# A change to a kernel

A Trainium2 kernel in Tile. Each change is traced through the code before it is run; then its result is given, and at the end why.

## The inputs

From the reference program:

~~~python
kernel_name = 'mk_gnn_preln_d1_gnn_r8_1a2732'
def setup_inputs(seed: int=0):
    np.random.seed(seed)
    _w = jnp.asarray
    def _rec_inputs():
        import jax
        import jax.numpy as jnp
        _gk = jax.random.key(seed)
        x = -0.0001394 + 0.9999 * jax.random.normal(jax.random.fold_in(_gk, 1), (6250, 768), jnp.float32)
        src = jax.random.randint(jax.random.fold_in(_gk, 2), (100000,), 0, 6250, jnp.int32)
        dst = jax.random.randint(jax.random.fold_in(_gk, 3), (100000,), 0, 6250, jnp.int32)
        _o = jnp.argsort(dst, stable=True)
        src = src[_o]
        dst = dst[_o]
        return (x, src, dst)
    x, src, dst = _rec_inputs()
    def _L0_gnn_setup():
        import jax, jax.numpy as jnp
        import numpy as np
        N = 6250
        E = 200000
        IN_DIM = 768
        HID = 256
        OUT_DIM = 768
        HEADS = 4
        NEG_SLOPE = 0.2
        def gat_conv(x, src, dst, W, a_src, a_dst, bias, heads):
            n = x.shape[0]
            h = (x @ W).reshape(n, heads, -1)
            alpha_s = (h * a_src[None]).sum(-1)
            alpha_d = (h * a_dst[None]).sum(-1)
            e = jax.nn.leaky_relu(alpha_s[src] + alpha_d[dst], NEG_SLOPE)
            m = jax.ops.segment_max(e, dst, num_segments=n)
            e = jnp.exp(e - m[dst])
            denom = jax.ops.segment_sum(e, dst, num_segments=n)
            alpha = e / (denom[dst] + 1e-16)
            out = jax.ops.segment_sum(h[src] * alpha[:, :, None], dst, num_segments=n)
            return out.reshape(n, -1) + bias
        key = jax.random.key(seed)
        ks = jax.random.split(key, 12)
        C1 = HID // HEADS
        x = jax.random.normal(ks[0], (N, IN_DIM), dtype=jnp.float32)
        edge_index = jax.random.randint(ks[1], (2, E), 0, N, dtype=jnp.int64)
        sc = lambda f: 1.0 / np.sqrt(f)
        W1 = jax.random.normal(ks[2], (IN_DIM, HEADS * C1), jnp.float32) * sc(IN_DIM)
        a_src1 = jax.random.normal(ks[3], (HEADS, C1), jnp.float32) * sc(C1)
        a_dst1 = jax.random.normal(ks[4], (HEADS, C1), jnp.float32) * sc(C1)
        b1 = jnp.zeros((HEADS * C1,), jnp.float32)
        W2 = jax.random.normal(ks[5], (HID, HID), jnp.float32) * sc(HID)
        a_src2 = jax.random.normal(ks[6], (1, HID), jnp.float32) * sc(HID)
        a_dst2 = jax.random.normal(ks[7], (1, HID), jnp.float32) * sc(HID)
        b2 = jnp.zeros((HID,), jnp.float32)
        Wm1 = jax.random.normal(ks[8], (HID, HID), jnp.float32) * sc(HID)
        bm1 = jnp.zeros((HID,), jnp.float32)
        Wm2 = jax.random.normal(ks[9], (HID, OUT_DIM), jnp.float32) * sc(HID)
        bm2 = jnp.zeros((OUT_DIM,), jnp.float32)
        return {'x': x, 'edge_index': edge_index, 'W1': W1, 'a_src1': a_src1, 'a_dst1': a_dst1, 'b1': b1, 'W2': W2, 'a_src2': a_src2, 'a_dst2': a_dst2, 'b2': b2, 'Wm1': Wm1, 'bm1': bm1, 'Wm2': Wm2, 'bm2': bm2}
    _L0_gnn_all = _L0_gnn_setup()
    _L0_gnn_in = {k: v for k, v in _L0_gnn_all.items() if k in ('W1', 'a_src1', 'a_dst1', 'b1', 'W2', 'a_src2', 'a_dst2', 'b2', 'Wm1', 'bm1', 'Wm2', 'bm2')}
    del _L0_gnn_all
    return {'x': x, 'src': src, 'dst': dst, 'L0_gnn_W1': _L0_gnn_in['W1'], 'L0_gnn_a_src1': _L0_gnn_in['a_src1'], 'L0_gnn_a_dst1': _L0_gnn_in['a_dst1'], 'L0_gnn_b1': _L0_gnn_in['b1'], 'L0_gnn_W2': _L0_gnn_in['W2'], 'L0_gnn_a_src2': _L0_gnn_in['a_src2'], 'L0_gnn_a_dst2': _L0_gnn_in['a_dst2'], 'L0_gnn_b2': _L0_gnn_in['b2'], 'L0_gnn_Wm1': _L0_gnn_in['Wm1'], 'L0_gnn_bm1': _L0_gnn_in['bm1'], 'L0_gnn_Wm2': _L0_gnn_in['Wm2'], 'L0_gnn_bm2': _L0_gnn_in['bm2']}
~~~

## The kernel

This version passes the check below. Parts that the changes do not touch are left out, as marked.

~~~python
from contextlib import ExitStack
from types import SimpleNamespace
import concourse.bass as bass
import concourse.tile as tile
from concourse import mybir
from concourse.bass import ds
from concourse.masks import make_identity
from concourse._compat import with_exitstack
F32 = mybir.dt.float32
BF16 = mybir.dt.bfloat16
I32 = mybir.dt.int32
AF = mybir.ActivationFunctionType
ALU = mybir.AluOpType
AX = mybir.AxisListType
P = 128
# ... lines 16 to 23 left out
NT = -(-N // P)
NQ = 4 * NT
TPG = 4
NG = NQ
# ... lines 28 to 36 left out
TPC = 8
# ... lines 38 to 41 left out
SOON_AT = {2 * g + 1: i for i, g in enumerate(SOON_GROUP)}
# ... lines 43 to 48 left out
NEXT_AT = {2 * g + 1: i for i, g in enumerate(NEXT_GROUP)}
# ... lines 50 to 52 left out
STEPS_AT = {t: [8 * t + 19 + k for k in (1, 2, 5, 8, 11, 14)] for t in range(NT - 2)}
# ... lines 54 to 79 left out
):
# ... lines 81 to 83 left out
    def pool(name, bufs, **kw):
        return ctx.enter_context(tc.tile_pool(name=name, bufs=bufs, **kw))
# ... lines 86 to 88 left out
    ps = edges_stack.enter_context(tc.tile_pool(name="ps", bufs=2, space=bass.MemoryType.PSUM))
# ... lines 90 to 92 left out
    ident = const.tile([P, P], F32, name="ident")
    make_identity(nc, ident)
# ... lines 95 to 109 left out
    both_ps = ps.tile([P, 4 * P], F32, name="iota_ps", bufs=1)
# ... lines 111 to 114 left out
    own_ps = part_ps(4 * P - at_ps[0])
# ... lines 116 to 139 left out
    for layer, H in heads.items():
        table[layer] = dram.tile([NT * P, TW[layer]], F32, name=f"table{layer}")
        sd[layer] = const.tile([P, NT, 2 * H], F32, name=f"sd{layer}")
    def with_scores(ps, wp, W, WT, A, K, H, name):
# ... lines 144 to 146 left out
        scores_in(ps, w, *loaded, K, H)
# ... lines 148 to 154 left out
    def scores_in(ps, w, wt, a, K, H, tag="e", bufs=None):
        nc.vector.tensor_copy(w[:, :, HID:], scores(ps, wt, a, K, H, tag, bufs))
    def scores(ps, wt, a, K, H, tag, bufs):
        p = ps.tile([P, K, 2 * H], F32, name="aps", tag=tag, **({"bufs": bufs} if bufs else {}))
# ... lines 159 to 163 left out
    def in_parts(eng, parts, f, a, b):
        eng.tensor_copy(parts[0], f)
        eng.tensor_sub(a, f, parts[0])
        eng.tensor_copy(parts[1], a)
        eng.tensor_sub(b, a, parts[1])
        eng.tensor_copy(parts[2], b)
# ... lines 170 to 184 left out
    def edge_places(ones):
        dst_i = ones.tile([P, NET], I32, name="dst_i")
        dri = ones.tile([NCH, CH], I32, name="dri")
        for to, of in ((src_i, src_cols), (dst_i, dst_cols), (dri, dst_rows)):
            nc.sync.dma_start(to, of)
            for _ in range(4):
# ... lines 191 to 200 left out
        for _ in range(13):
            yield
        drm = ones.tile([NCH, CH], BF16, name="drm")
        nc.scalar.activation(dst_f, dst_i, AF.Copy)
        yield
        for d, to in ((dst_i, dcol), (dri, drm)):
            nc.vector.tensor_scalar(d, d, PAD_DST | P - 1, None, ALU.bitwise_and)
            yield
            nc.scalar.activation(to, d, AF.Copy)
# ... lines 210 to 219 left out
    gp = edges_stack.enter_context(tc.tile_pool(name="gathered", bufs=AHEAD + 2))
# ... lines 221 to 226 left out
        return gp.tile([P, TPG, max(TW.values())], F32, name="G")[:, :, :TW[layer]]
    def pair_in(layer):
        if half_free[layer]:
            return half_free[layer].pop()
        G = rows_in(layer)
# ... lines 232 to 243 left out
    def soon_places(k):
        step, n = TPG * (SOON_GROUP[2] - SOON_GROUP[0]), len(SOON[k::2])
        assert all(b - a == step // TPG for a, b in zip(SOON_GROUP, SOON_GROUP[2:]))
        first = 2 * soon_pair[k]
        of = src_i[:, first:first + step * n].rearrange("p (n s) -> p n s", s=step)[:, :, :2]
        ok = soon_ok[:, k, :n]
        nc.vector.tensor_tensor(ok, of, soon_end[:, k, :n].unsqueeze(2).to_broadcast([P, n, 2]), ALU.is_lt)
        nc.vector.tensor_tensor(soon_i[:, k, :n], of, ok, ALU.mult)
# ... lines 252 to 259 left out
    def soon_away(held):
        for i in list(soon_G)[:max(len(soon_G) - held, 0)]:
            nc.sync.dma_start(soon_d[i], soon_G.pop(i).rearrange("p t c -> p (t c)"))
# ... lines 263 to 277 left out
    def present(pool, ok):
        d = pool.tile([P, P], F32, name="present", bufs=2)
        nc.scalar.activation(d, ident, AF.Copy, scale=ok)
        return d
    def soon_missing(pool, G, k):
        if 0 <= k < 2 * len(SOON):
            i, t = divmod(k, 2)
            there, hit = SOON[i], soon_hit.pop(k)
            assert not any(T in renewed for T in range(there, NT))
            d = present(pool, soon_ok[:, i % 2, i // 2, t:t + 1])
            soon_p[k] = ps.tile([P, NW[1]], F32, name="missing1", tag="n")
# ... lines 289 to 292 left out
    def soon_whole(G, k):
        if 0 <= k < 2 * len(SOON):
            i, t = divmod(k, 2)
            nc.scalar.activation(G[soon_pair[i] // 2][:, 2 + t, :NW[1]], soon_p.pop(k), AF.Copy)
# ... lines 297 to 301 left out
    def next_places(i):
        of = src_i[:, 2 * next_pair[i]:2 * next_pair[i] + 2]
        nc.vector.tensor_scalar(next_ok[:, i], of, float(NEXT[i] * P), None, ALU.is_lt)
        nc.vector.tensor_tensor(next_i[:, i], of, next_ok[:, i], ALU.mult)
# ... lines 306 to 312 left out
    def next_away():
        for i in range(len(NEXT)):
            nc.sync.dma_start(next_d[i], next_G.pop(i))
# ... lines 316 to 327 left out
    def next_missing(pool, G, i, t):
        there, hit = NEXT[i], next_hit.pop((i, t))
        d = present(pool, next_ok[:, i, t:t + 1])
        next_p[i, t] = ps.tile([P, NW[2]], F32, name="missing2", tag="n")
# ... lines 332 to 335 left out
    def next_whole(G, i, t):
        nc.scalar.activation(G[next_pair[i] // 2][:, 2 + t, :NW[2]], next_p.pop((i, t)), AF.Copy)
    def next_steps(g, pool, G):
        for i, at in enumerate(NEXT_GROUP):
            if g == at - 10:
                next_sources(pool, i)
            for t in range(2):
                first = at - 6 + 4 * t
# ... lines 344 to 350 left out
    with tc.tile_pool(name="w1p", bufs=1) as wp, tc.tile_pool(name="x1", bufs=6) as xp, \
            tc.tile_pool(name="wk1", bufs=3) as wk, tc.tile_pool(name="once", bufs=1) as ones:
        xs, xTs, means, cents, rs = {}, {}, {}, {}, {}
        def fetch_x(i):
            xs[i], _ = load_x(xp, i)
# ... lines 356 to 360 left out
        def moments(i):
            xt = xs[i] if i in TURNED else xs.pop(i)
# ... lines 363 to 372 left out
        def spread_means(i):
            mv, rstd = means[i]
            if i in TURNED:
                c = wk.tile([P, KI, P], F32, name="cent", bufs=2)
                nc.vector.tensor_scalar(c.rearrange("p k n -> p (k n)"), xs.pop(i), mv[:, 0:1], 0.0,
                                        ALU.subtract, ALU.max)
                half = KI // 2
                turned = [ps.tile([P, half, P], F32, name="x_ps", tag=tag, bufs=1)
                          for tag in ("factors", "parts")]
                for k in range(KI):
                    nc.tensor.transpose(turned[k // half][:, k % half], c[:, k], ident)
                means[i] = turned, rstd
                return
            m_ps = ps.tile([P, P], F32, name="mean_ps", tag="n")
            nc.tensor.transpose(m_ps, mv[:, 0:1].to_broadcast([P, P]), ident)
            means[i] = m_ps, rstd
        def centre(i):
            m_ps, rstd = means.pop(i)
            if i in TURNED:
                r = wk.tile([P, KI, P], F32, name="r", bufs=2)
                for k, half in enumerate(m_ps):
                    n = half.shape[1]
                    nc.scalar.activation(r[:, k * n:k * n + n], half, AF.Copy)
# ... lines 396 to 398 left out
            nc.vector.tensor_sub(c, xTs.pop(i), m_ps.unsqueeze(1).to_broadcast([P, KI, P]))
# ... lines 400 to 402 left out
        def features1(i):
            r, rstd = rs.pop(i)
            h_ps = ps.tile([P, HID + 8], F32, name="h_ps", tag="o", bufs=3)
# ... lines 406 to 411 left out
        def keep1(i, h_ps, rstd):
            row = kept[i]
            nc.scalar.activation(heads_row(row)[:, :, :HID // 4],
                                 h_ps[:, :HID].rearrange("p (h c) -> p h c", h=4), AF.Copy, scale=rstd)
            if i >= BARE:
                nc.scalar.activation(sd[1][:, i], h_ps[:, HID:], AF.Copy, scale=rstd)
                powers(row[:, RW[1]:RW[1] + 4], row[:, RW[1] + 4:NW[1]], sd[1][:, i, :4])
        def halve(of, a1b):
            ha = wk.tile([P, 8, HID // 4], F32, name="ha", bufs=2)
            nc.gpsimd.tensor_tensor(ha.rearrange("p (k h) c -> p k h c", k=2),
                                    of.unsqueeze(1).to_broadcast([P, 2, 4, HID // 4]), a1b, ALU.mult)
            for n in (HID // 8, HID // 16):
                hb = wk.tile([P, 8, n], F32, name=f"ha{n}", bufs=2 if n > 16 else 6)
                nc.gpsimd.tensor_tensor(hb, ha[:, :, :n], ha[:, :, n:], ALU.add)
                ha = hb
            return ha
        def scores1(i):
            nc.vector.tensor_reduce(sd[1][:, i], halves.pop(i), AX.X, ALU.add)
# ... lines 430 to 435 left out
        warm_ps = ps.tile([P, 4 * P], F32, name="warm_ps", tag="o", bufs=3)
        def warm(n):
            for _ in range(n):
# ... lines 439 to 451 left out
        def spread_a1():
            p = ps.tile([P, 4 * P], F32, name="a1_ps", tag="o", bufs=3)
            for k in range(4):
                nc.tensor.transpose(p[:, k * P:(k + 1) * P], a1c[:, k:k + 1].to_broadcast([P, P]), ident)
# ... lines 456 to 462 left out
        for i in range(NT):
            h = features1(i)
            if i == 0:
                a1_ps = spread_a1()
                centre(1)
                nc.scalar.activation(a1b.rearrange("p k h c -> p (k h c)"), a1_ps, AF.Copy)
                score_w = [halve(w1[:, k, :HID].rearrange("p (h c) -> p h c", h=4), a1b) for k in range(KI)]
                moments(2)
            elif i == 1:
# ... lines 472 to 491 left out
            if 3 <= i < 3 + KI // 2:
                for k in range(2 * i - 6, 2 * i - 4):
                    nc.vector.tensor_reduce(w1[:, k, HID:], score_w[k], AX.X, ALU.add)
# ... lines 495 to 510 left out
                nc.gpsimd.memset(row[:, NW[1]:], 0.0)
    def prepare(wk, layer, H):
        win = wk.tile([P, NG + 4, 3 * H if layer == 1 else 1], BF16 if layer == 1 else F32, name="win")
        own = wk.tile([P, NT, H], F32, name="own")
        with tc.tile_pool(name=f"prep{layer}", bufs=1) as tmp:
            return prepared(tmp, layer, H, win, own)
    def prepared(wk, layer, H, win, own):
        s, d = sd[layer][:, :, :H], sd[layer][:, :, H:]
        rho = wk.tile([P, NT, H], F32, name="rho")
        nc.scalar.activation(rho, d, AF.Exp, scale=SLOPE - 1.0)
        if layer == 1:
            parts = wk.tile([P, NT, H, 3], BF16, name="parts")
            nc.vector.tensor_copy(parts[:, :, :, 0], rho)
            r1 = wk.tile([P, NT, H], F32, name="r1")
            nc.vector.tensor_sub(r1, rho, parts[:, :, :, 0])
            nc.vector.tensor_copy(parts[:, :, :, 1], r1)
            r2 = wk.tile([P, NT, H], F32, name="r2")
            nc.vector.tensor_sub(r2, r1, parts[:, :, :, 1])
            nc.vector.tensor_copy(parts[:, :, :, 2], r2)
            pv = parts.rearrange("p n h k -> p n (h k)").unsqueeze(2)
        else:
            pv = rho.unsqueeze(2)
        for q in range(4):
            r = slice(32 * q, 32 * q + 32)
            to = win[r, q:q + NG].rearrange("p (n j) k -> p n j k", j=4)
            of = pv[r].to_broadcast([32, NT, 4, win.shape[2]])
            if q % 2:
                nc.scalar.activation(to, of, AF.Copy)
            else:
                nc.vector.tensor_copy(to, of)
        nc.vector.memset(win[64:96, 0:2], 0.0)
        nc.vector.memset(win[96:128, 0:3], 0.0)
        nc.vector.memset(win[0:32, NG:NG + 4], 0.0)
        e1 = wk.tile([P, NT, H], F32, name="e1")
        nc.scalar.activation(e1, s, AF.Exp)
        e2 = wk.tile([P, NT, H], F32, name="e2")
        nc.scalar.activation(e2, s, AF.Exp, scale=SLOPE)
        v = wk.tile([P, NT, H], F32, name="v")
        nc.vector.tensor_mul(v, e2, rho)
        nc.vector.tensor_max(own, v, e1)
        nc.vector.tensor_reduce(flags[:, layer - 1:layer], sd[layer].rearrange("p n k -> p (n k)"),
                                AX.X, ALU.max, apply_absolute_value=True)
        return SimpleNamespace(win=win, own=own)
    drow, mask = {}, {}
    at_end = []
    def rest(n):
        k = 0
        while k < (1 if at_end else n):
            k += 1
            yield 1
    def fetch_rows(r):
        n = min(2, NT - 2 * r) * 16 * P
        if n > 0:
            drow[r] = layer1.rows.tile([P, 32 * P], BF16, name="drow")
            nc.sync.dma_start(drow[r][:, :n], bcast(dmod_d, n, r * 32 * P))
    def layer_edges(layer, H, node, pre, matched, pre_pool):
        C = HID // H
        with tc.tile_pool(name=f"eg{layer}", bufs=6) as eg, \
                tc.tile_pool(name=f"hw{layer}", bufs=4 if layer == 1 else 11) as hwp, \
                tc.tile_pool(name=f"sum{layer}", bufs=4) as sums, \
                tc.tile_pool(name=f"sm{layer}", bufs=4) as sm:
# ... lines 572 to 581 stand in the diff
                          for tag in ("factors", "parts")]
            def tiles(g):
                return range(max(TPG * g, FIRST) - TPG * g, min(TPG * g + TPG, LAST) - TPG * g)
            def gather(g):
                if not 0 <= g < NG:
                    return
                at, back = (SOON_AT, soon_back) if layer == 1 else (NEXT_AT, next_back)
                G[g] = rows_in(layer)
                for t in tiles(g):
                    k = TPG * g + t
                    if k // 2 in at:
                        if t % 2 == 0:
                            back(at[k // 2], G[g][:, t:t + 2])
                        continue
                    n = min(P, LEAD + E - k * P)
                    if n < P:
                        nc.vector.memset(G[g][:, t], 0.0)
                    nc.gpsimd.indirect_dma_start(
                        out=G[g][:n, t], out_offset=None, in_=table[layer],
                        in_offset=bass.IndirectOffsetOnAxis(ap=src_i[:n, k:k + 1], axis=0))
            def both(u):
                return tiles(2 * u)[0], TPG + tiles(2 * u + 1)[-1] + 1
            def make_mask(u):
                if layer == 2 or not 0 <= u < NU:
                    return
                a, b = (t * P for t in both(u))
                mask[u] = layer1.masks.tile([P, 8 * P], BF16, name="mask")
                at = u % 4 * 8 * P
                nc.scalar.activation(mask[u][:, a:b], drow[u // 4][:, at + a:at + b], AF.Abs,
                                     bias=less_p)
                nc.scalar.activation(mask[u][:, a:b], mask[u][:, a:b], AF.Relu, bias=ones_c, scale=-1.0)
            def make_hot(g):
                if not 0 <= g < NG:
                    return
                T = tiles(g)
                k, n = TPG * g + T[0], len(T)
                hot[g] = (eg if layer == 1 else hwp).tile([P, TPG, P], F32, name="hot")
                nc.vector.tensor_tensor(
                    hot[g][:, T[0]:T[0] + n], iota_ps.unsqueeze(1).to_broadcast([P, n, P]),
                    dcol[:, k:k + n].unsqueeze(2).to_broadcast([P, n, P]), ALU.is_equal)
            def ranges(t):
                for u in (2 * t, 2 * t + 1):
                    a, b = both(u)
                    yield u, u % 2 * 8, a, b
            def meet(t):
                if t >= NT:
                    return
                if layer == 2:
                    for u in (2 * t, 2 * t + 1):
# ... lines 631 to 658 stand in the diff
                    return
                n, u = of.stop - of.start, g // 2
                Gg = G[g][:, of]
                if layer == 1:
                    e1, e2 = Gg[:, :, RW[1]:RW[1] + 4], Gg[:, :, RW[1] + 4:NW[1]]
                    at = TPG * (g % 4) + first
                    rho, v, w = (e_ps[g // 4][:, at:at + n, k * H:(k + 1) * H] for k in range(3))
                    nc.vector.tensor_mul(v, e2, rho)
                    nc.vector.tensor_max(w, v, e1)
                    hw = hwp.tile([P, TPG, H, C + 1], F32, name="hw")
                    nc.vector.tensor_mul(
                        hw[:, of], Gg[:, :, :RW[1]].rearrange("p t (h c) -> p t h c", h=H),
                        w.unsqueeze(3).to_broadcast([P, n, H, C + 1]))
                else:
                    row, e1, e2 = rho_ps[u // 2 % 2][:, u % 2], Gg[:, :, HID:HID + 1], Gg[:, :, HID + 2:NW[2]]
                    if one_by_one:
                        for k in range(of.start, of.stop):
                            nc.vector.tensor_scalar(u_ps[:, k % 2], row, e2[:, k - first],
                                                    e1[:, k - first], ALU.mult, ALU.max)
                            nc.vector.tensor_mul(hot[g][:, k], hot[g][:, k], u_ps[:, k % 2])
                    else:
                        for k in range(of.start, of.stop, 2):
                            m = min(2, of.stop - k)
                            a, b = e1[:, k - first:k - first + m], e2[:, k - first:k - first + m]
                            nc.vector.tensor_mul(u_ps[:, :m], row.unsqueeze(1).to_broadcast([P, m, P]),
                                                 b.to_broadcast([P, m, P]))
                            nc.vector.tensor_max(u_ps[:, :m], u_ps[:, :m], a.to_broadcast([P, m, P]))
                            nc.vector.tensor_mul(hot[g][:, k:k + m], hot[g][:, k:k + m], u_ps[:, :m])
                if u not in o_ps:
                    o_ps[u] = ps.tile([P, RW[layer]], F32, name="o_ps", tag="o", bufs=3)
                for k in range(of.start, of.stop):
                    r = (hw[:, k].rearrange("p h c -> p (h c)") if layer == 1 else
                         Gg[:, k - first, :RW[2]])
                    nc.tensor.matmul(o_ps[u], hot[g][:, k], r, start=(g % 2 == 0 and k == 0),
                                     stop=(g % 2 == 1 and k == tiles(g)[-1]))
            def pair(g, p):
                if g >= NG - 3:
                    group(g, 2 * p, 2, g == NG - 1)
                elif p == 1:
                    group(g, 0, TPG)
            done, run, late, begun = {}, {}, [], {}
            def take_sum(u):
                acc = sums.tile([P, RW[layer]], F32, name="acc")
                if u == 0:
                    nc.vector.tensor_copy(acc, o_ps.pop(u))
                else:
                    nc.vector.scalar_tensor_tensor(acc, run[0], keep[:, u % 2:u % 2 + 1],
                                                   o_ps.pop(u), ALU.mult, ALU.add)
                for Q in (2 * u - 1, 2 * u):
                    t, q = divmod(Q, 4)
                    if not 0 <= t < NT - 1:
                        continue
                    if q == 0:
                        done[t] = sums.tile([P, RW[layer]], F32, name="sum", bufs=3)
                    r = slice(32 * q, 32 * q + 32)
                    nc.scalar.activation(done[t][r], acc[r], AF.Copy)
                    if q == 3:
                        late.append(node.steps(t, done.pop(t)))
                        begun[late[-1]] = t
                run[0] = acc
                return acc
            def carry_over(acc):
                nc.vector.memset(acc[96:], 0.0)
                run[0] = node.whole(NT - 1, acc)
            def gather_up(u):
                if u == NU - 1:
                    late.append(node.steps(NT - 1, None, run[0], o_ps.pop(u)))
                    return
                acc = take_sum(u)
                if u == NU - 2:
                    carry_over(acc)
            def advance(g, half=0):
                if layer == 2:
                    for step in list(late):
                        at = STEPS_AT[begun[step]]
                        while at and at[0] <= 2 * g + half:
                            at.pop(0)
                            next(step, 0)
                        if not at:
                            late.remove(step)
                    return
                for _ in range(2 if NG - 4 <= g < NG - 2 else 1):
                    for step in list(late):
                        if next(step, 0) == 0:
                            late.remove(step)
            if layer == 1:
                fetch_rows(0)
# ... lines 746 to 752 stand in the diff
            make_hot(0)
            for g in range(AHEAD):
                gather(g)
            gathered = AHEAD
            matched()
# ... lines 758 to 766 stand in the diff
                g = h // 2
                if h % 2 == 0:
                    return None
                if g % 2 and 5 <= g < NG - 6:
                    return (g - 5) // 2
                return {NG - 6: NU - 5, NG - 5: NU - 4, NG - 3: NU - 3}.get(g)
            def last_pairs():
                idle_ps = ps.tile([P, 4 * P], F32, name="idle_ps", tag="o", bufs=3)
                def stay_warm(n):
                    for _ in range(n):
                        nc.tensor.matmul(idle_ps, idle[:, :P], idle, start=True, stop=True)
                acc = take_sum(NU - 2)
                before, = late
                stay_warm(8)
                pair(NG - 2, 0)
                next(before)
                carry_over(acc)
                next(before)
                stay_warm(2)
                next(before)
                pair(NG - 2, 1)
                next(before)
                pair(NG - 1, 0)
                pair(NG - 1, 1)
                next(before)
                last = node.steps(NT - 1, None, run[0], o_ps.pop(NU - 1))
                for of in (last, last, before, last, before, before, last):
                    next(of, 0)
                late.clear()
            hot_at, made = {}, 1
            for g in range(NG):
                lead = 1 + (max(0, min(6, (g - NG + 25) // 3)) if layer == 2 else g >= NG - 4)
                hot_at[g] = range(made, min(NG, g + 1 + lead))
                made = hot_at[g].stop
            for g in range(NG):
                t, j = divmod(g, 4)
                if layer == 2 and g >= NG - 2:
                    if g == NG - 2:
                        last_pairs()
                    continue
                if g == NG - 2:
                    at_end.append(g)
                while gathered < min(NG, g + 1 + min(AHEAD, max(4, SHORT - g), max(2, SHORT + 19 - g))):
                    gather(gathered)
                    gathered += 1
                pair(g, 0)
                if g == NG - 1:
                    pair(g, 1)
                if g == NG - 2:
                    gather_up(NU - 2)
                advance(g)
                if taken_up(2 * g) is not None:
                    gather_up(taken_up(2 * g))
                for h in hot_at.get(g, ()):
# ... lines 821 to 841 stand in the diff
                            if g == hits_at + 3 + (k % 2 == 0):
                                soon_whole(G, k)
                            if g == hits_at:
                                soon_hits(pre_pool, k)
                            if g == hits_at + 1 + (k % 2 == 0):
                                soon_missing(pre_pool, G, k)
                        if g == at - 13:
                            soon_sources(pre_pool, i)
                else:
                    next_steps(g, pre_pool, G)
                if layer == 1 and 100 <= g < 100 + len(NEXT):
                    next_places(g - 100)
                if g < NG - 1:
                    pair(g, 1)
# ... lines 856 to 865 stand in the diff
            if layer == 1:
                gather_up(NU - 1)
                advance(NG)
            while late:
                advance(NG)
            at_end.clear()
    def turn(o, p):
        for j in range(KH):
            nc.tensor.transpose(p[:, j], o[:, j * P:(j + 1) * P], ident)
    def straighten(wk, layer, p):
        rT = wk.tile([P, KH, P], F32, name="rT")
        for j in range(KH):
            nc.scalar.activation(rT[:, j], p[:, j], AF.Relu, bias=bT[layer][:, j:j + 1])
        return rT
    with tc.tile_pool(name="w2p", bufs=1) as wp, tc.tile_pool(name="wk2", bufs=2) as wk:
        soon_away(SOON_HELD // 2)
        w2 = wp.tile([P, KH, HID + 2], F32, name="w2")
        nc.sync.dma_start(w2[:, :, :HID], W2.rearrange("(k p) f -> p k f", p=P))
        w2_in = weights_in(wp, W2T, A2, KH, 1, "w2")
        class Node1:
            own = []
            def prefetch(self, t):
# ... lines 888 to 902 stand in the diff
                nc.vector.tensor_mul(mine, heads_row(kept[t]),
                                     self.own[t].unsqueeze(2).to_broadcast([P, 4, n]))
                all_ = wk.tile([P, 4, n], F32, name="all_")
                nc.vector.tensor_add(all_, mine, sum_.rearrange("p (h c) -> p h c", h=4))
                return all_
            def steps(self, t, sum_, most=None, last=None):
                C = HID // 4
                if most is None:
                    if not at_end:
                        yield from rest(10 if t < NT - 5 else 2)
                    all_ = self.whole(t, sum_)
                else:
                    all_ = wk.tile([P, 4, C + 1], F32, name="all_")
                    nc.vector.tensor_add(all_, most, last.rearrange("p (h c) -> p h c", h=4))
                rden = rden_ps[:, t % 2 * 4:t % 2 * 4 + 4]
                nc.vector.reciprocal(rden, all_[:, :, C])
                o = wk.tile([P, HID], F32, name="o")
                nc.vector.tensor_mul(o.rearrange("p (h c) -> p h c", h=4), all_[:, :, :C],
                                     rden.unsqueeze(2).to_broadcast([P, 4, C]))
                p = ps.tile([P, KH, P], F32, name="tp", tag="n")
                turn(o, p)
                yield from rest(4)
                rT = straighten(wk, 1, p)
                h_ps = ps.tile([P, HID + 2], F32, name="h_ps", tag="n")
                for k in range(KH):
                    nc.tensor.matmul(h_ps, rT[:, k], w2[:, k], start=(k == 0), stop=(k == KH - 1))
                yield from rest(4)
                renewed.add(t)
                row = kept[t][:, :TW[2]]
                nc.scalar.activation(row[:, :HID], h_ps[:, :HID], AF.Copy)
                powers(row[:, HID:HID + 1], row[:, HID + 2:NW[2]], h_ps[:, HID:HID + 1])
                nc.vector.memset(row[:, HID + 1:HID + 2], 1.0)
                nc.sync.dma_start(table[2][t * P:(t + 1) * P], row)
                nc.scalar.activation(sd[2][:, t], h_ps[:, HID:], AF.Copy)
        with tc.tile_pool(name="rows", bufs=2) as layer1.rows, \
                tc.tile_pool(name="masks", bufs=6) as layer1.masks, tc.tile_pool(name="pre1", bufs=1) as pre:
            pre1 = prepare(pre, 1, 4)
            layer_edges(1, 4, Node1(), pre1,
                        lambda: scores_in(ps, w2, *w2_in, KH, 1, "parts", 1), pre)
    with tc.tile_pool(name="wmp", bufs=1) as wp, tc.tile_pool(name="x3", bufs=3) as xp, \
            tc.tile_pool(name="wk3", bufs=2) as wk, tc.tile_pool(name="pre2", bufs=1) as pre:
        wm1 = wp.tile([P, KH, HID], F32, name="wm1")
        wm2 = wp.tile([P, KH, OUT_DIM], F32, name="wm2")
        bm1c = wp.tile([P, KH], F32, name="bm1c")
        bm2r = wp.tile([3, OUT_DIM], BF16, name="bm2r")
        ones_r = wp.tile([3, P], BF16, name="ones_r")
        half = OUT_DIM // 2
        pre2 = SimpleNamespace()
        bad_i = const.tile([1, 1], I32, name="bad_i")
        def matched():
            vars(pre2).update(vars(prepare(pre, 2, 1)))
            nc.scalar.dma_start(wm1, Wm1.rearrange("(k p) f -> p k f", p=P))
            nc.scalar.dma_start(wm2, Wm2.rearrange("(k p) f -> p k f", p=P))
            with nc.allow_non_contiguous_dma(reason="256 numbers"):
                nc.scalar.dma_start(bm1c, bm1.rearrange("(k p) -> p k", p=P))
            nc.scalar.dma_start(bm2r, bm2_d)
            nc.vector.memset(ones_r, 1.0)
        def hold(ok):
            bad = ok.tile([P, 4], F32, name="bad")
            rel, far = (ok.tile([P, NET], F32, name=name) for name in ("rel", "far"))
            nc.vector.tensor_sub(rel, dst_f, wbase.rearrange("p g t -> p (g t)"))
            nc.vector.tensor_reduce(flags[:, 2:3], rel, AX.X, ALU.min)
            nc.vector.tensor_scalar(far, dst_f, float(N), -float(PAD_DST), ALU.is_ge, ALU.mult)
            nc.vector.tensor_add(far, rel, far)
            nc.vector.tensor_reduce(flags[:, 3:4], far, AX.X, ALU.max)
# ... lines 968 to 970 left out
            n_ps = ps.tile([1, 4], F32, name="n_ps", tag="n")
            nc.tensor.matmul(n_ps, ones_c, bad, start=True, stop=True)
            n_sb = ok.tile([1, 1], F32, name="n_sb")
            nc.vector.tensor_reduce(n_sb, n_ps, AX.X, ALU.add)
            nc.vector.tensor_scalar(bad_i, n_sb, 1.0, None, ALU.min)
        def start_y(s, y_ps=None, last=False):
            if y_ps is None and last:
                y_ps = ps.tile([P, half], F32, name="y_ps", tag="o", bufs=3)
            elif y_ps is None:
                y_ps = ps.tile([P, half], F32, name="y_ps", tag="n")
            nc.tensor.matmul(y_ps, ones_r, bm2r[:, s * half:(s + 1) * half], start=True, stop=False)
            return y_ps
        class Node2:
# ... lines 984 to 995 left out
            def prefetch(self, t):
                if t % 2 and t < NT - 1:
                    self.fetch(t - 1)
                if t == 3:
                    with tc.tile_pool(name="ok", bufs=1) as ok:
# ... lines 1001 to 1006 left out
            def whole(self, t, sum_):
                all_ = wk.tile([P, RW[2]], F32, name="all_")
                if t == NT - 1:
                    nc.vector.scalar_tensor_tensor(all_, kept[t][:, :RW[2]], pre2.own[:, t], sum_,
                                                   ALU.mult, ALU.add)
                else:
                    mine = mine_ps[:, :RW[2]]
                    nc.vector.tensor_scalar(mine, kept[t][:, :RW[2]], pre2.own[:, t], None, ALU.mult)
                    nc.vector.tensor_add(all_, mine, sum_)
                return all_
            def steps(self, t, sum_, most=None, last=None):
# ... lines 1018 to 1027 left out
                nc.scalar.activation(o, all_[:, :HID], AF.Copy, scale=rden)
                p, m_ps = ps.tile([P, 2, KH, P], F32, name="tp", tag="n").rearrange("p s k n -> s p k n")
# ... lines 1030 to 1042 left out
                xt, n = self.xs.pop(t)
# ... lines 1044 to 1074 left out
        layer_edges(2, 1, Node2(), pre2, matched, pre)
# ... lines 1076 to 1078 left out
def general(ctx, tc, v):
    nc = tc.nc
    KH = HID // P
    const, dram, bcast, ident, sd, table = (
        v[k] for k in ("const", "dram", "bcast", "ident", "sd", "table"))
    NTP = NT + 1
    RWG = 4 * (HID // 4 + 1)
    with ExitStack() as own:
        def pool(name, bufs, **kw):
            return own.enter_context(tc.tile_pool(name=name, bufs=bufs, **kw))
        keepp = pool("gen", 1)
        sm = pool("gsm", 1)
        wk = pool("gwk", 1)
        ps = pool("gps", 2, space=bass.MemoryType.PSUM)
# ... lines 1093 to 1104 left out
        with tc.tile_pool(name="gonce", bufs=1) as ones:
# ... lines 1106 to 1110 left out
            nc.vector.tensor_reduce(ends[:NCH, 0:1], drf, AX.X, ALU.min)
# ... lines 1112 to 1115 left out
            nc.vector.tensor_reduce(ends[:NCH, 1:2], real, AX.X, ALU.max)
# ... lines 1117 to 1130 left out
        with nc.allow_non_contiguous_dma(reason="four numbers a node"):
# ... lines 1132 to 1139 left out
        def chunk(layer, H, c, b):
            C = HID // H
            idx = sm.tile([P, TPC], I32, name="idx")
            nc.sync.dma_start(idx, v["src_cols"][:, ds(c * TPC, TPC)])
            di = sm.tile([P, TPC], I32, name="di")
            nc.sync.dma_start(di, v["dst_cols"][:, ds(c * TPC, TPC)])
            df = sm.tile([P, TPC], F32, name="df")
            nc.vector.tensor_copy(df, di)
            TWl = v["TW"][layer]
            G = wk.tile([P, TPC, TWl], F32, name="G", tag="G")
# ... lines 1150 to 1153 left out
            if layer == 1:
                sc = sm.tile([P, TPC, 4], F32, name="sc")
# ... lines 1156 to 1161 left out
            s_in = sm.tile([P, H, TPC], F32, name="s_in")
            nc.scalar.activation(s_in, sc.rearrange("p t h -> p h t"), AF.Copy)
            s_ps = ps.tile([P, P], F32, name="s_ps", tag="tp")
            nc.tensor.transpose(s_ps[:H * TPC], s_in.rearrange("p h t -> p (h t)"), ident)
            s_sb = sm.tile([H * TPC, P], F32, name="s_sb")
            nc.scalar.activation(s_sb, s_ps[:H * TPC], AF.Copy)
            s_d = gdram.tile([H * TPC, P], F32, name="s_d", tag=f"s_d{layer}")
            nc.sync.dma_start(s_d, s_sb)
            drow = wk.tile([P, CH], F32, name="drow", tag="drow")
            nc.scalar.dma_start(drow, bcast(dstf_d[ds(c, 1)], CH))
            base = sm.tile([P, 1], F32, name="base")
            nc.vector.tensor_copy(base, first[:, ds(b, 1)])
            nid = sm.tile([P, 2], F32, name="nid")
            nc.vector.tensor_scalar(nid, pidx, base, None, ALU.add)
            drel = sm.tile([P, TPC], F32, name="drel")
# ... lines 1177 to 1185 left out
            top = sm.tile([P, 2, H], F32, name="top")
            junk = wk.tile([P, CH], F32, name="junk", tag="junk")
            for h in range(H):
                S = wk.tile([P, CH], F32, name="S", tag="S")
                nc.sync.dma_start(S, bcast(s_d, CH, h * CH))
                for w in range(2):
                    nc.vector.tensor_tensor_reduce(
                        out=junk, in0=pen[:, w], in1=S, scale=1.0, scalar=-BIG,
                        op0=ALU.add, op1=ALU.max, accum_out=top[:, w, h:h + 1])
            was = sm.tile([P, 2, 2, H], F32, name="was")
            nc.vector.tensor_copy(was, st[:, ds(b, 2), :, :H])
            new = sm.tile([P, 2, H], F32, name="new")
            nc.vector.tensor_max(new, was[:, :, 0], top)
            both = sm.tile([P, 2, 2, H], F32, name="both")
            nc.vector.tensor_add(both[:, :, 0], was[:, :, 0], was[:, :, 1])
            nc.vector.tensor_add(both[:, :, 1], new, was[:, :, 1])
            m = sm.tile([P, 2, 3, H], F32, name="m")
# ... lines 1203 to 1207 left out
            fall = sm.tile([P, 2, H], F32, name="fall")
            nc.vector.tensor_sub(fall, m[:, :, 0], m[:, :, 1])
            fade = sm.tile([P, 2, H], F32, name="fade")
            nc.scalar.activation(fade, fall, AF.Exp)
            e_ps = ps.tile([P, TPC, 2, H], F32, name="e_ps", tag="mm")
            for t in range(TPC):
                for w in range(2):
                    nc.tensor.matmul(e_ps[:, t], mask[:, w, t * P:(t + 1) * P], m[:, w, 1:3],
                                     start=(w == 0), stop=(w == 1))
            z = sm.tile([P, TPC, H], F32, name="z")
            nc.vector.tensor_add(z, sc, e_ps[:, :, 1])
            l = sm.tile([P, TPC, H], F32, name="l")
            nc.vector.scalar_tensor_tensor(l, z, SLOPE, z, ALU.mult, ALU.max)
            d = sm.tile([P, TPC, H], F32, name="d")
            nc.vector.tensor_sub(d, l, e_ps[:, :, 0])
            dn = sm.tile([P, TPC, H], F32, name="dn")
            nc.vector.tensor_scalar(dn, d, 0.0, None, ALU.min)
            wt = sm.tile([P, TPC, H], F32, name="wt")
# ... lines 1226 to 1231 left out
            nc.scalar.activation(hw[:, :, :, C], wt, AF.Copy)
# ... lines 1233 to 1238 left out
            for w in range(2):
                o_ps = ps.tile([P, RWG], F32, name="o_ps", tag="o")
# ... lines 1241 to 1252 left out
        def turned(layer, H, i):
            C = HID // H
            av = acc[:, ds(i, 1), :H * (C + 1)].rearrange("p t (h c) -> p (t h) c", h=H)
            den = sm.tile([P, H], F32, name="den")
            nc.vector.tensor_scalar(den, av[:, :, C], 1e-16, None, ALU.add)
            rden = sm.tile([P, H], F32, name="rden")
# ... lines 1259 to 1262 left out
            p = ps.tile([P, KH, P], F32, name="tp", tag="tp")
            for j in range(KH):
                nc.tensor.transpose(p[:, j], o[:, j * P:(j + 1) * P], ident)
# ... lines 1266 to 1271 left out
        w2 = v["with_scores"](ps, keepp, v["W2"], v["W2T"], v["A2"], KH, 1, "gw2")
        with tc.For_i(0, NT) as i:
            rT = turned(1, 4, i)
            h_ps = ps.tile([P, HID + 2], F32, name="h_ps", tag="mm")
# ... lines 1276 to 1278 left out
            nc.scalar.activation(row[:, :HID + 1], h_ps[:, :HID + 1], AF.Copy)
            nc.vector.memset(row[:, HID + 1:], 1.0)
            nc.sync.dma_start(table[2][ds(i * P, P)], row)
            nc.scalar.activation(sd[2][:, ds(i, 1)], h_ps[:, HID:].unsqueeze(1), AF.Copy)
# ... lines 1283 to 1294 left out
        def finish(i, first, n):
# ... lines 1296 to 1299 left out
            m_ps = ps.tile([P, KH, P], F32, name="m_ps", tag="mm")
# ... lines 1301 to 1308 left out
            for s in range(2):
                y_ps = ps.tile([P, half], F32, name="y_ps", tag="e")
# ... lines 1311 to 1317 left out
        finish(NT - 1, slice((NT - 1) * P, N), N - (NT - 1) * P)
def kernel(**inputs):
# ... lines 1320 to 1326 left out
    def by_head(*vectors):
        H, C = vectors[0].shape
# ... lines 1329 to 1353 left out
    args = [nc.dram_tensor(name, a.shape, mybir.dt.from_np(a.dtype), kind="ExternalInput").ap()
# ... lines 1355 to 1360 left out
~~~

## The check

Each version is built for the chip and then run in the instruction-level simulator with its race detector on. The run must end, and the outputs must be finite and agree with the reference within bounds. A version can fail by a data race, a semaphore race, a deadlock, NaN or inf, wrong values, a read of memory that it has not written, or a refusal by the build. The simulator fills memory that was never written with NaN and refuses most reads of bytes that still belong to an earlier tile. Tile gives a tile its slot at its first write; tiles of one tag take their slots in the order in which the code first writes them, while other ready work may be reordered; a deadlock over slots is found when the kernel is built. The race detector takes semaphore waits and drains, with what follows from them, as order. Queue order serves between TensorE's matmuls and transposes, except in the row-tile case below; on another engine it does not order a compute instruction's write after an earlier compute instruction's read, whatever the distance. It also counts as data races, when nothing orders them, two engines on one PSUM bank and 32-partition quadrant, reads included; two matmuls from different row tiles of one tiling mode into one bank and quadrant; and two Pool instructions in which different Q7 cores both read or both write the same 16 partitions, the cores being counted from each operand's start partition. A wait on an engine's compute instruction covers its earlier compute instructions. Most reads of SBUF or PSUM bytes last written under another tensor's name are refused, padding included.

## Change 1, to the kernel above

~~~diff
--- before.py
+++ after.py
@@ -572,10 +572,16 @@
             G, hot, e_ps, o_ps = {}, {}, {}, {}
             parts = {}
             if layer == 1:
-                bank = ps.tile([P, 4 * P], F32, name="factors", tag="factors", bufs=1)
-                factors, rest_ps = bank[:, :2 * 16 * 3 * H], bank[:, 2 * 16 * 3 * H:]
-                factors = factors.rearrange("p (s t k) -> p s t k", s=2, t=16)
-                node.keep_own(pre.own, rest_ps)
+                node.keep_own(pre.own)
+                lanes = ps.tile([P, 4 * P], F32, name="lanes", tag="parts", bufs=1)
+                nc.vector.memset(lanes, 0.0)
+                add_up = sm.tile([P, 4 * H], BF16, name="add_up", bufs=1)
+                nc.vector.memset(add_up, 0.0)
+                for j in range(4):
+                    r = slice(32 * j, 32 * j + 32)
+                    nc.vector.tensor_reduce(
+                        add_up[r, j * H:(j + 1) * H],
+                        ident[r, 32 * j:32 * j + 3 * H].rearrange("p (h k) -> p h k", k=3), AX.X, ALU.max)
             else:
                 u_ps = mine_ps[:, :2 * P].rearrange("p (t n) -> p t n", t=2)
                 rho_ps = [ps.tile([P, 2, P], F32, name="rho_ps", tag=tag, bufs=1)
@@ -631,28 +637,29 @@
                         nc.tensor.transpose(rho_ps[t % 2][:, u % 2],
                                             pre.win[:, 2 * u + 2].to_broadcast([P, P]), ident)
                     return
-                parts[t] = ps.tile([P, 16, 3 * H], F32, name="e_parts", tag="parts", bufs=1)
                 for u, at, a, b in ranges(t):
                     m = mask.pop(u)
-                    for k in range(a, b):
-                        nc.tensor.matmul(parts[t][:, at + k], m[:, k * P:(k + 1) * P],
-                                         pre.win[:, 2 * u + 2], start=True, stop=True)
-            def met(t):
-                (_, _, a, _), (_, at, _, b) = ranges(t)
-                return slice(a, at + b)
-            def parts_out(t):
-                if t >= NT:
-                    return
-                to = sm.tile([P, 16, 3 * H], F32, name="parts_sb", bufs=3)
-                nc.scalar.activation(to[:, met(t)], parts[t][:, met(t)], AF.Copy)
-                parts[t] = to
+                    for k in range(a, b, 4):
+                        q, n = (at + k) // 4, (min(k + 4, b) - k) * P
+                        nc.tensor.matmul(lanes[32 * q:32 * q + 3 * H, :n], pre.win[:, 2 * u + 2],
+                                         m[:, k * P:k * P + n], start=True, stop=True,
+                                         tile_position=(0, 32 * q))
+            def lanes_out(t):
+                if t < NT:
+                    parts[t] = sm.tile([P, 4 * P], BF16, name="lanes_sb", bufs=2)
+                    nc.scalar.activation(parts[t], lanes, AF.Copy)
+            def spread(t):
+                if t < NT:
+                    of = parts.pop(t)
+                    parts[t] = ps.tile([P, 4, 4 * H], F32, name="e_parts", tag="factors", bufs=1)
+                    for c in range(4):
+                        nc.tensor.matmul(parts[t][:, c], of[:, c * P:(c + 1) * P], add_up, start=True, stop=True)
             def join(t):
                 if layer == 2 or t >= NT:
                     return
-                e_ps[t] = factors[:, t % 2]
-                nc.vector.tensor_reduce(
-                    e_ps[t][:, met(t), :H],
-                    parts.pop(t)[:, met(t)].rearrange("p t (h k) -> p t h k", k=3), AX.X, ALU.add)
+                e_ps[t] = sm.tile([P, 16, 3 * H], F32, name="factors", bufs=3)
+                nc.scalar.activation(e_ps[t].rearrange("p (j c) k -> p c j k", c=4)[:, :, :, :H],
+                                     parts.pop(t).rearrange("p c (j h) -> p c j h", h=H), AF.Copy)
             def group(g, first, n, one_by_one=False):
                 of = slice(first, min(first + n, tiles(g)[-1] + 1))
                 if of.start >= of.stop:
@@ -746,7 +753,7 @@
                 soon_away(0)
                 fetch_rows(1)
                 soon_sources(pre_pool, 0)
-                for u in range(4):
+                for u in range(6):
                     make_mask(u)
             else:
                 next_away()
@@ -758,9 +765,12 @@
             meet(0)
             if layer == 2:
                 meet(1)
-            if layer == 1:
-                parts_out(0)
-            join(0)
+            else:
+                lanes_out(0)
+                spread(0)
+                join(0)
+                meet(1)
+                lanes_out(1)
             def taken_up(h):
                 if layer == 2:
                     return UP_AT.get(h)
@@ -821,21 +831,29 @@
                     make_hot(h)
                 if j == 0:
                     if layer == 1 and t % 2 == 0:
-                        fetch_rows(t // 2 + 2)
+                        fetch_rows(t // 2 + 3)
                     node.prefetch(t)
                     if layer == 1:
-                        meet(t + 2 if t > 0 else 1)
+                        spread(t + 2 if t > 0 else 1)
+                        meet(t + 3 if t > 0 else 2)
                 elif j == (2 if t < NT - 1 else 1):
                     node.ahead(t)
-                elif j % 2 and (layer == 2 or t > 0):
-                    make_mask((g + (11 if layer == 1 else 7)) // 2)
+                elif j % 2 and layer == 1 and t > 0:
+                    make_mask((g + 15) // 2)
                 if layer == 1 and t == 0:
-                    for u in ((), (4, 5), (6,), (7,))[j]:
+                    for u in ((6, 7), (), (8,), (9,))[j]:
                         make_mask(u)
+                    if j == 0:
+                        fetch_rows(2)
                     if j == 1:
-                        parts_out(1)
+                        join(1)
+                        lanes_out(2)
                     if j == 2:
-                        meet(2)
+                        spread(2)
+                        meet(3)
+                if layer == 1 and t > 0:
+                    if j == 2:
+                        lanes_out(t + 3)
                 if layer == 1:
                     for i, at in enumerate(SOON_GROUP):
                         for k, hits_at in ((2 * i, at - (8 if at <= SHORT else 6)), (2 * i + 1, at - (5 if at <= SHORT else 4))):
@@ -856,10 +874,10 @@
                 if layer == 2 and j == 3:
                     meet(t + 2)
                 advance(g, 1)
-                if j == 3:
-                    if layer == 1:
-                        parts_out(t + 2)
-                    join(t + 1)
+                if j == 3 and layer == 1:
+                    if t == 0:
+                        lanes_out(3)
+                    join(t + 2)
                 if taken_up(2 * g + 1) is not None:
                     gather_up(taken_up(2 * g + 1))
                 hot.pop(g, None)
@@ -888,15 +906,11 @@
                 pass
             def ahead(self, t):
                 pass
-            def keep_own(self, own, rest_ps):
-                n = 0
-                for to in (own_ps, rest_ps):
-                    m = min(NT - n, to.shape[1] // 4)
-                    to = to[:, :4 * m].rearrange("p (n h) -> p n h", h=4)
-                    nc.vector.tensor_copy(to, own[:, n:n + m])
-                    self.own.extend(to[:, k] for k in range(m))
-                    n += m
-                assert n == NT
+            def keep_own(self, own):
+                n = own_ps.shape[1] // 4
+                to = own_ps[:, :4 * n].rearrange("p (n h) -> p n h", h=4)
+                nc.vector.tensor_copy(to, own[:, :n])
+                self.own.extend((to if k < n else own)[:, k] for k in range(NT))
             def whole(self, t, sum_):
                 n = HID // 4 + 1
                 mine = mine_ps.rearrange("p (h c) -> p h c", h=4)
~~~

### Trace

1. The diff, hunk by hunk.
- Hunk 1: the PSUM `factors` bank goes. New: PSUM `lanes` [128,512] F32 (tag "parts", bufs=1, memset) and SBUF `add_up` [128,16] BF16.
- Hunk 2: `meet` writes `lanes` by column-tiled matmuls. `lanes_out` copies to `lanes_sb` (bufs=2). `spread` writes PSUM `e_parts` (tag "factors", bufs=1). `join` fills SBUF `factors` (bufs=3).
- Hunk 3: six masks up front instead of four.
- Hunk 4: prologue `lanes_out(0)`, `spread(0)`, `join(0)`, `meet(1)`, `lanes_out(1)`.
- Hunk 5: `fetch_rows` runs earlier; `spread`, `meet`, `make_mask`, `lanes_out` move.
- Hunk 6: `join(t + 2)` at j == 3.
- Hunk 7: `keep_own` uses `own_ps` and then SBUF `own`.

2. Constants: N=6250, NT=49, NG=196, H=4, 3H=12. NU is taken as 98, two groups per u.

3. Does anything else claim tag "parts" while `lanes` lives? The unchanged line is `lambda: scores_in(ps, w2, *w2_in, KH, 1, "parts", 1)`, called as `matched()`. It reaches `p = ps.tile([P, K, 2 * H], F32, name="aps", tag=tag, ...)` with tag "parts" and bufs 1, in the same pool `ps`. So `lanes` and `aps` share one slot.

4. Order of first writes under that tag in layer 1. `nc.vector.memset(lanes, 0.0)` stands at the head of `layer_edges`. `matched()` comes later, after the `gather` loop and directly before `meet(0)`. The lines that write `aps` are left out, but `scores_in` reads it with `tensor_copy(w[:, :, HID:], scores(...))`, so it is written inside that call. The code order is `lanes`, then `aps`. Tiles of one tag are first written in code order, so `lanes` takes the only slot and `aps` waits for its release. In the old code `aps` came first and was released before `parts[0]`, and each `parts[t]` was short-lived.

5. When is `lanes` released? It is a single tile for the whole layer. Its last accessor is `lanes_out(48)`, issued at t=45, j=2 (g=182). `aps` cannot be written before that.

6. What depends on `aps`? The copy fills `w2[:, :, HID:]`. Every `Node1.steps` reads those columns: `nc.tensor.matmul(h_ps, rT[:, k], w2[:, k], ...)` with `h_ps` [P, HID+2]. So no node's `h_ps` matmul can run before `lanes_out(48)`.

7. Does `lanes_out(48)` depend on those matmuls? Followed backward:
- `lanes_out(48)` needs a `lanes_sb` slot (bufs=2), freed by `spread(46)`.
- `spread(46)` needs the single "factors" slot, freed by `join(45)`.
- `join(45)` needs an SBUF `factors` slot (bufs=3), freed when `e_ps[42]` has been read by `group(168..171)`.
- Those groups allocate `hw` (bufs=4), so the matmuls of groups up to about 167 must have run into `o_ps` (tag "o", bufs=3).
- An `o_ps` slot is freed by `take_sum`, which needs `acc` (4 slots). `acc` is freed after the copies into `done[t]` (name "sum", bufs=3).
- `done[t]` is freed by `self.whole(t, sum_)`, which writes `all_` in `wk2` (bufs=2). `all_` is freed by the `tensor_mul` into `o` (bufs=2). `o` is freed by `turn(o, p)` into `tp` (tag "n").

8. Run of the node chain with `w2` incomplete. Node 0: `tp` is written, `straighten` writes `rT` slot 0 and frees `tp`; the reader of `rT`, the `h_ps` matmul, waits on `w2`. Node 1 takes `rT` slot 1 and waits in the same way. Node 2: `rT` has no slot, so `straighten` cannot run and its `tp` stays held. This holds even if `h_ps` of node 0 did not also block tag "n" (2 slots) by first-write order, which would stop the chain earlier. At most two `tp`, two `o`, two `all_` and three `sum` tiles buffer beyond that, about eleven nodes at the most generous count. Step 7 needs `take_sum` up to about u=80, that is `done[t]` up to about t=38. The cycle closes: `aps` → release of `lanes` → `lanes_out(48)` → edge groups → node steps → `w2[:, :, HID:]` → `aps`. No reordering of ready work breaks it, since each link is a data or slot dependency.

9. Is a refusal met earlier, while tracing? Operands in turn.
- `nc.vector.tensor_reduce(add_up[r, ...], ident[r, ...], AX.X, ALU.max)`: the BF16 output comes from max, not a sum; input and output start at 32j; columns reach 96+12=108, inside 128.
- The `meet` matmul has `win` BF16 [128,12] stationary and the mask BF16 moving with n ≤ 512. The output starts at partition 32q. The Trainium skill, "TensorE: Matmul & The Clock Gate", requires the column position to equal the output's start partition, and `tile_position=(0, 32 * q)` meets this. The row position stays 0, so there is no cross-row-tile write. q=(at+k)//4 spans 0..3 with at in {0,8}.
- `join`: a 4-D SBUF output and a PSUM F32 input on ScalarE, both [P,4,4,4].
- PSUM tags are unchanged in number, and "factors" and "parts" hold one bank each.

10. Mask timing. `meet(3)` at g=2 pops masks 6 and 7, made at g=0. `meet(4)` at g=4 pops 8 and 9, made at g=2 and g=3. g=5 makes (5+15)//2=10, g=7 makes 11, for `meet(5)` at g=8. g=183 asks for 99, which `0 <= u < NU` rejects; 97 is made at g=179 for `meet(48)` at g=180. Every pop finds its key.

11. Row fetches. Mask 8 reads `drow[2]`, fetched at g=0. With bufs=2 it replaces `drow[0]`, whose masks 0..3 are done. `fetch_rows(3)` is issued at g=0 before masks 6 and 7; `drow[3]` is first written before `drow[2]`, so `drow[3]` takes the slot of `drow[0]` (correcting the line above) and `drow[2]` waits for masks 6 and 7. Mask 8, 9 then follow. `fetch_rows(4)` at g=8 needs a slot; `drow[2]` is freed by mask 11 at g=7. The order holds.

12. The `parts` dictionary: `lanes_out(2)` g=1, `spread(2)` g=2, `join(2)` g=3; `lanes_out(3)` g=3, `spread(3)` g=4, `join(3)` g=7. Each `e_ps[t]` exists before group 4t. The memset covers the unwritten rows of `lanes`, and BF16 parts pass exactly. `k` stepping by 4 assumes `a` is a multiple of 4; FIRST is left out.

13. Weighing. Steps 9 to 12 show no refusal or key error in the printed lines. The single "parts" slot is taken by the long-lived `lanes` before `aps` is written, and the release of `lanes` depends on `aps` through the node steps. This slot cycle is certain on every schedule and should be found at build, ahead of any fault in values. The forecast is a deadlock.

Verdict before the run: it deadlocks (chance of passing: 4 in 100).

### Result

The version deadlocked.

~~~text
DeadlockException: Deadlock detected!
Tile aps_2323 (needed by I-2324, InstMatmult from kernel.py::161) is waiting for a slot of tag 'parts' of pool 'ps' (bufs=1); all of that tag's slots are held by lanes_2177.
Tile G_2418 (needed by I-2421, InstDMACopy from kernel.py::605) is waiting for a slot of tag 'G' (without tag= or offset=, a tile's tag is its name) of pool 'gathered' (bufs=10); all of that tag's slots are held by G_2219, G_2232, G_2245, G_2258, G_2271, G_2284, G_2297, G_2310, G_2348, G_2391.
Tile drow_2380 (needed by I-2381, InstDMACopy from kernel.py::565) is waiting for a slot of tag 'drow' (without tag= or offset=, a tile's tag is its name) of pool 'rows' (bufs=2); all of that tag's slots are held by drow_2195, drow_2363.
If the tiles on a line above must be live at the same time, raise bufs= for their tag or give some of them another tag.
  line 1371, in kernel: with tile.TileContext(nc) as tc:
~~~

## Trying a fix

Steps 3 to 8 found this: `aps_2323` waits for the "parts" slot (bufs=1) held by `lanes_2177`. The G and drow lines follow from that stall. The repair tried here gives `aps` a slot of short-lived tiles: "factors", unused in layer 1 until `spread(0)`.

~~~diff
--- before.py
+++ after.py
@@ -953,5 +953,5 @@
             pre1 = prepare(pre, 1, 4)
             layer_edges(1, 4, Node1(), pre1,
-                        lambda: scores_in(ps, w2, *w2_in, KH, 1, "parts", 1), pre)
+                        lambda: scores_in(ps, w2, *w2_in, KH, 1, "factors", 1), pre)
     with tc.tile_pool(name="wmp", bufs=1) as wp, tc.tile_pool(name="x3", bufs=3) as xp, \
             tc.tile_pool(name="wk3", bufs=2) as wk, tc.tile_pool(name="pre2", bufs=1) as pre:
~~~

`aps` now precedes every layer-1 `e_parts` in "factors" and is released once copied into `w2`, so `lanes` can keep "parts". Both tags keep one slot, so PSUM use is unchanged. The `drow` and mask slots recycle in code order. What remains is a fault the deadlock hid: the column-tiled writes, partial lanes at an unprinted FIRST, or a race. `group` starts at tile 0, which makes FIRST = 0 likely. Chance of passing: 85 in 100.

The patched version passed the check.

The run confirms that the tag was the fault: with one argument changed, the version passes, though it was not run on a chip. The patch cures the cycle and keeps the whole change. It gives up little: the first `e_parts` must wait for the copy out of `aps`. Moving `lanes` and its memset below `matched()` is another place to mend. The try calls "factors" unused in layer 1 until `spread(0)`; that holds inside `layer_edges` only, since `spread_means` earlier writes `x_ps` tiles under both tags for the tiles in `TURNED`. The forecast's FIRST = 0 rests on left-out lines, and the run does not show its value.

## Why change 1 failed

The deciding rule comes from the description of the check and the code: one tag with bufs=1 has one slot, taken at a tile's first write and kept until its last access. First writes under a tag keep the order of the code, so no reordering lets the later tile in first.

In the earlier passing kernel `matched()` came before `parts[0]`, so `aps` used the slot and released it first, and each later tile of the tag in layer 1 was short-lived.

On a chip. The build stops while the instructions are being ordered, so no program exists and nothing reaches a chip.

The trace in hindsight. Steps 3 and 4 decided it and hold: `lanes` and `aps` share the one "parts" slot, and the memset precedes `matched()`. Step 11 first says that `drow[2]` replaces `drow[0]`, but `fetch_rows(3)` is issued first and takes that slot, as the step itself then corrects.

Step 4 inferred the write of `aps` from left-out lines; the message confirms it as a matmul. Step 2 guessed NU, and step 12 left FIRST open; the result gives neither value. Step 8 pictures node steps starting, whereas eight of the ten held `G` tiles have ids below that of `aps`, so the ordering likely stopped before group 0 finished. Step 11 cleared `drow`, and the patched version supports that: it leaves the row fetches as change 1 has them and passes, so the `drow` wait in the message was downstream of the "parts" wait. Step 9's doubt is settled: no refusal came first.

To carry over. When a change turns a short-lived tile under a bufs=1 tag into one that lives through a whole loop, list every other tile of that tag, including those made inside callbacks with the tag passed as an argument. Check that each is either written and released before the long-lived tile's first write, a memset included, or first written after it in code order and needed by nothing that the long-lived tile's last access depends on, with no fixed engine order (`manual_schedule`) that puts its write ahead of such work on the same engine. Otherwise move its write, give it another tag whose slot comes free in time, or raise `bufs` if there is room.
